# A change to a kernel

A Trainium2 kernel in raw Bass. Each change is traced through the code before it is run; then its result is given, and at the end why.

## The inputs

From the reference program:

~~~python
kernel_name = 'mk_gnn_resnorm_d2_gnn_r16_3ba587'
~~~

The reference program's inputs, by name, type and shape:

~~~text
x: float32 [625, 512]
src: int32 [20625]
dst: int32 [20625]
edge_type_2: int32 [20625]
L0_gnn_W: float32 [512, 512]
L0_gnn_b: float32 [512]
L0_gnn_gamma: float32 [512]
L0_gnn_beta: float32 [512]
L1_gnn_basis1: float32 [30, 512, 512]
L1_gnn_att1: float32 [2, 30]
L1_gnn_gate_w1: float32 [2, 512, 1]
L1_gnn_root1: float32 [512, 512]
L1_gnn_bias1: float32 [512]
L1_gnn_basis2: float32 [30, 512, 512]
L1_gnn_att2: float32 [2, 30]
L1_gnn_gate_w2: float32 [2, 512, 1]
L1_gnn_root2: float32 [512, 512]
L1_gnn_bias2: float32 [512]
~~~

## The kernel

This version passes the check below. Parts that the changes do not touch are left out, as marked.

~~~python
from contextlib import ExitStack
import numpy as np
import concourse.bass as bass
from concourse import mybir
F32 = mybir.dt.float32
F32R = mybir.dt.float32r
F16 = mybir.dt.float16
BF16 = mybir.dt.bfloat16
U16 = mybir.dt.uint16
I32 = mybir.dt.int32
ALU = mybir.AluOpType
ACT = mybir.ActivationFunctionType
AX = mybir.AxisListType
P = 128
N = 625
D = 512
E = 20625
NB = 30
R = 2
PC = 125
NC = N // PC
KC = D // P
N2 = N + 1
HALF = ((0, 320), (320, N2 - 320))
T = -(-E // P)
G = 6
NG = T // G
W = 32
WIN = R * W
BW = N - 1 + W
ROWS = T // 2
MAXW = -(-N // W)
assert T == NG * G and T == 2 * ROWS and G % 2 == 0
KB = 4
PB = NB * KB
CH = 8
SUB = 4
RING = 4
OH = 6
WBLK = 6
EPS = 1e-5
def gnn_block(nc, x, src, dst, etype, W0, b0, gamma, beta,
              basis1, att1, gate1, root1, bias1, basis2, att2, gate2, root2, bias2, out):
    ctx = ExitStack()
    def sem(name):
        return ctx.enter_context(nc.semaphore(name))
    def sb(name, shape, dt, scope=ctx):
        return scope.enter_context(nc.sbuf_tensor(name, shape, dt))
    def share(*phases):
        def length(tensors):
            return sum(int(np.prod(shape[1:])) * (2 if dt in (F16, BF16, U16) else 4) for _, shape, dt in tensors)
# ... lines 52 to 63 left out
    with ctx:
        reg_r = share([("basis_ring", [P, RING, SUB, D], F32)], [("res", [PC, NC, D], F32)])
        ring, res = reg_r["basis_ring"], reg_r["res"]
# ... lines 67 to 74 left out
        w0_raw, xw, rows_i, BB = (reg_b[n] for n in ("w0_raw", "xw", "rows_i", "BB"))
# ... lines 76 to 87 left out
        xT_full, xT_lo, xT_hi, z, AT, dinv_b, diag, root1_raw, x_sum, root1_lo, root1_hi, zg = (
            reg_z[n] for n in ("xT_full", "xT_lo", "xT_hi", "z", "AT", "dinv_b", "diag", "root1_raw", "x_sum", "root1_lo", "root1_hi", "zg"))
# ... lines 90 to 93 left out
        w0T_full, w0T_lo, w0T_hi, hf, r1T, root2_raw, root2_lo, root2_hi = (
            reg_q[n] for n in ("w0T_full", "w0T_lo", "w0T_hi", "hf", "r1T", "root2_raw", "root2_lo", "root2_hi"))
# ... lines 96 to 100 left out
        ident = sb("ident", [P, P], F32)
        ident16 = sb("ident16", [P, P], BF16)
        iota_f = sb("iota_f", [P, 640], F16)
        ones_r = sb("ones_r", [PC, P], F32R)
        ones_f = sb("ones_f", [P, P], F32)
# ... lines 106 to 111 left out
        attp = sb("attp", [PB, 2, R], F32)
        mask4 = sb("mask4", [PB, KB], F32)
        S = sb("S", [PB, 2, SUB, 32], F32)
        gw = sb("gw", [P, 2, KC, R], F32)
        gw_hl = sb("gw_hl", [P, 2, KC, 2, R], F32R)
        pair_sum = sb("pair_sum", [2 * R, R], F32)
# ... lines 118 to 129 left out
        psM = ctx.enter_context(nc.psum_tensor("psM", [P, 4, 512], F32))
        psE = ctx.enter_context(nc.psum_tensor("psE", [P, 2, 512], F32))
        psW = ctx.enter_context(nc.psum_tensor("psW", [P, 2, 512], F32))
        rows_set = sem("rows_set")
        edges_in, att_in = sem("edges_in"), sem("att_in")
        x_in, w0_in, small_in = sem("x_in"), sem("w0_in"), sem("small_in")
        root1_in, root2_in, bias2_in = sem("root1_in"), sem("root2_in"), sem("bias2_in")
        basis_in = [sem(f"basis_in{i}") for i in range(RING)]
        basis_used = sem("basis_used")
        w_hi, w_lo = sem("w_hi"), sem("w_lo")
        w_moved = [sem(f"w_moved{i}") for i in range(2)]
        consts = sem("consts")
# ... lines 142 to 144 left out
        ident_in = sem("ident_in")
# ... lines 146 to 156 left out
        in_lo, in_hi = sem("in_lo"), sem("in_hi")
# ... lines 158 to 175 left out
        def use(name, by):
            uses[name] = len(releaser)
            releaser.append(by)
# ... lines 179 to 194 left out
        NBB = -(-NC * R * NC // 4)
# ... lines 196 to 204 left out
        for L in range(2):
# ... lines 206 to 218 left out
        def bank(name):
            return psM[:, uses[name] % 4, :]
        def wait_full(eng, name):
            eng.wait_ge(main_full, uses[name] + 1)
        def release(ins, name, by):
            assert releaser[uses[name]] == by
            ins.then_inc(free_act if by == "act" else free_dve, 1)
        def wait_free(pe, name):
            before = uses[name] - 4
            if before >= 0:
                by = releaser[before]
                pe.wait_ge(free_act if by == "act" else free_dve, releaser[:before + 1].count(by))
        def natural(ap):
            return ap.rearrange("p (k c u) -> p c u k", k=KB, c=KC)
        def in_q(ap):
            return ap.rearrange("p (c u k) -> p c u k", k=KB, c=KC)
        def q_as_natural(ap):
            return ap.rearrange("p (c u k) -> p k c u", k=KB, c=KC)
        def w_block(L, kc):
            b = L * KC + kc
            return w03[:, b % WBLK] if b % WBLK < 4 else w45[:, b % WBLK - 4]
        FIRST_LATE = 2 * (WBLK - KC) + CH
        def edge_rows(eng, a, v):
            whole = E // (2 * P)
            eng.dma_start(rows_i[0:whole, a], v[0:whole * 2 * P].rearrange("(t h e) -> t h e", h=2, e=P)) \
                .then_inc(edges_in, 16)
            eng.dma_start(rows_i[whole:ROWS, a].rearrange("t h e -> t (h e)")[:, 0:E - whole * 2 * P],
                          v[whole * 2 * P:E].rearrange("(t e) -> t e", t=1)).then_inc(edges_in, 16)
        block = ctx.enter_context(nc.Block())
        @block.sync
        def _(sp):
            sp.wait_ge(rows_set, 3)
            edge_rows(sp, 1, dst)
            for L, a in enumerate((att1, att2)):
                for r in range(R):
                    sp.dma_start(attp[:, L, r], a[r].unsqueeze(1).broadcast_to([NB, KB]),
                                 allow_slow_non_contiguous=True).then_inc(att_in, 16)
            def load(n):
                L, c, g = n // (CH * SUB), n // SUB % CH, n % SUB
                if n >= RING:
                    sp.wait_ge(basis_used, n - RING + 1)
                rows = (basis1, basis2)[L].rearrange("b (k c j g) o -> (b k) c g j o", k=KB, c=CH, j=4, g=SUB)
                sp.dma_start(ring[0:PB, n % RING], rows[:, c, g]).then_inc(basis_in[n % RING], 16)
            def move(cc):
                L, c = cc // CH, cc % CH
                sp.wait_ge(w_lo, cc + 1)
                if L * KC + c // 2 >= WBLK:
                    sp.wait_ge(main_full, uses[("Z", 0, NC - 1, R - 1)] + 1)
                elif L * KC + c // 2 >= 4:
                    sp.wait_ge(adj_used, T)
                for r in range(R):
                    for j in range(4):
                        sp.dma_start(w_block(L, c // 2)[64 * (c % 2) + 16 * j:64 * (c % 2) + 16 * j + 16, r]
                                     .bitcast(F32),
                                     stage[32 * j + 16 * r:32 * j + 16 * r + 16, cc % 2].bitcast(F32)
                                     ).then_inc(w_moved[cc % 2], 16)
            for n in range(2 * CH * SUB):
                load(n)
                if n >= SUB and n % SUB == SUB - 1 and n // SUB <= FIRST_LATE:
                    move(n // SUB - 1)
            for cc in range(FIRST_LATE, 2 * CH):
                move(cc)
            for c in range(NC):
                sp.wait_ge(o_ready, c + 1)
                sp.dma_start(out.rearrange("(c p) o -> p c o", p=PC)[:, c], xs[:, c]).then_inc(out_done, 16)
            sp.wait_ge(out_done, 16 * NC)
        @block.gpsimd
        def _(pool):
            chained = [0]
            def link(ins):
                chained[0] += 1
                ins.then_inc(pchain, 1)
                pool.wait_ge(pchain, chained[0])
# ... lines 292 to 296 left out
            nc.gpsimd.affine_select(out=ident[:], in_=ident[:], compare_op=ALU.not_equal, fill=1.0, base=0,
                                    pattern=[[-1, P]], channel_multiplier=1).then_inc(consts, 1)
            nc.gpsimd.iota(iota_f[:], pattern=[[1, 640]], base=0, channel_multiplier=0,
                           allow_small_or_imprecise_dtypes=True).then_inc(consts, 1)
            nc.gpsimd.memset(mhalf[:], -0.5).then_inc(consts, 1)
            nc.gpsimd.memset(ones_f[:], 1.0).then_inc(consts, 1)
            nc.gpsimd.memset(BB[:, NC * R * N:].bitcast(F32), 0.0).then_inc(consts, 1)
            nc.gpsimd.memset(B[:], 0).then_inc(consts, 1)
            def diff(g):
                n = min(G, T - g * G)
                if g >= 2:
                    pool.wait_ge(win_ready, g - 1)
                nc.gpsimd.tensor_tensor(
                    oh_diff[:, g % 2, 0:n * WIN].rearrange("p (t w) -> p t w", t=n),
                    iota_f[:, 0:WIN].unsqueeze(1).broadcast_to([P, n, WIN]),
                    key[:, g * G:g * G + n].unsqueeze(2).broadcast_to([P, n, WIN]),
                    ALU.subtract).then_inc(diff_ready, 1)
            pool.wait_ge(consts, 6)
            pool.wait_ge(key_ready, 1)
            diff(0)
# ... lines 317 to 328 left out
            def small(dst_ap, src_ap):
                pool.dma_start(dst_ap, src_ap, allow_slow_non_contiguous=True).then_inc(small_in, 16)
# ... lines 331 to 338 left out
            def inverse_root(t, width, by=rstd_ready):
                nc.gpsimd.tensor_tensor(t, t, mhalf[0:t.shape[0], 0:width], ALU.pow).then_inc(by, 1)
# ... lines 341 to 361 left out
        def _(pe):
            last = [None]
            def mm3(o, l_hi, l_lo, r_hi, r_lo, start, stop):
                nc.tensor.matmul(o, l_hi, r_hi, start=start, stop=False)
                nc.tensor.matmul(o, l_hi, r_lo, start=False, stop=False)
                last[0] = nc.tensor.matmul(o, l_lo, r_hi, start=False, stop=stop)
            def done():
                last[0].then_inc(main_full, 1)
            def basis(cc):
                L = cc // CH
                if cc == 0:
                    pe.wait_ge(ident_in, 2)
                if cc >= 2:
                    pe.wait_ge(w_lo, cc - 1)
                for g in range(SUB):
                    n = cc * SUB + g
                    pe.wait_ge(basis_in[n % RING], 16 * (n // RING + 1))
                    for j in range(4):
                        m = nc.tensor.matmul(psW[32 * j:32 * j + 32, cc % 2, :], S[:, L, g, :],
                                             ring[0:PB, n % RING, j, :], start=(g == 0), stop=(g == SUB - 1))
                    m.then_inc(basis_used, 1)
            pe.wait_ge(consts, 4)
            pe.wait_ge(rows_ready, 1)
            for a in range(3):
                wait_free(pe, ("edge", a))
                for h in range(2):
                    last[0] = nc.tensor.transpose(bank(("edge", a))[:, h * ROWS:(h + 1) * ROWS], rows_f[:, a, h, :],
# ... lines 389 to 407 left out
            for k in range(KC):
                wait_free(pe, ("w0T", k))
                for o in range(KC):
                    last[0] = nc.tensor.transpose(bank(("w0T", k))[:, o * P:(o + 1) * P],
                                                  w0_raw[:, o, k * P:(k + 1) * P], ident[:])
                done()
            def xw_chunk(c):
                pe.wait_ge(in_lo, NC + KC)
                wait_free(pe, ("xw", c))
                for k in range(KC):
                    n = slice(c * PC, (c + 1) * PC)
                    mm3(bank(("xw", c))[0:PC, :], xT_hi[:, k, n], xT_lo[:, k, n], w0T_hi[:, k], w0T_lo[:, k],
                        k == 0, k == KC - 1)
                done()
            for g in range(NG):
                pe.wait_ge(win_ready, g + 1)
                if g >= 2:
                    pe.wait_ge(win_added, g - 1)
                n = min(G, T - g * G)
                for j in range(n):
# ... lines 428 to 430 left out
                        m = nc.tensor.matmul(psE[0:PC, g % 2, c * WIN:(c + 1) * WIN],
                                             oh_src[:, t % OH, c * PC:(c + 1) * PC],
                                             oh_win[:, g % 2, j * WIN:(j + 1) * WIN],
                                             start=(j == 0 and c == 0), stop=(j == n - 1 and c == NC - 1),
                                             skip_group_check=True)
                    m.then_inc(adj_used, 1)
                if g >= 12 and (g - 12) < NC:
                    xw_chunk(g - 12)
                if g % 4 == 3:
                    basis(g // 4)
            more = nc.values_load(more_i[0:1, 0:1], engines=[mybir.EngineType.PE], min_val=0, max_val=N // W)
            with pe.If(more > 0):
                with pe.Fori(0, more) as r:
                    with pe.Fori(0, T) as t:
                        pe.wait_ge(gen_ready, r * T + t + 1)
                        for c in range(NC):
                            m = nc.tensor.matmul(psE[0:PC, 0, c * WIN:(c + 1) * WIN], oh_src[:, 0, c * PC:(c + 1) * PC],
                                                 oh_win[:, 0, 0:WIN], start=(c == 0), stop=(c == NC - 1),
                                                 skip_group_check=True)
                        m.then_inc(gen_used, 1)
            basis(6)
            pe.wait_ge(at_ready, 1)
            wait_free(pe, "deg")
            for c in range(NC):
                for s in range(NC):
                    last[0] = nc.tensor.matmul(bank("deg")[0:PC, 2 * c:2 * c + 2], AT[:, s, c * PC:(c + 1) * PC],
                                               ones_r[:, 0:2], start=(s == 0), stop=(s == NC - 1))
            done()
            basis(7)
            pe.wait_ge(diag_ready, 1)
            for h, (c0, c1) in enumerate(((0, 4), (4, NC))):
                wait_free(pe, ("dinv", h))
                for c in range(c0, c1):
                    last[0] = nc.tensor.matmul(bank(("dinv", h))[:, (c - c0) * PC:(c - c0 + 1) * PC], ones_f[0:PC, :],
                                               diag[:, c, :], start=True, stop=True)
# ... lines 466 to 494 left out
                pe.wait_ge(x1_ready, c + 1)
                wait_free(pe, ("x1T", c))
                for k in range(KC):
                    last[0] = nc.tensor.transpose(bank(("x1T", c))[:, k * PC:(k + 1) * PC],
                                                  xs[:, c, k * P:(k + 1) * P], ident[0:PC, 0:PC])
                done()
            basis(10)
            pe.wait_ge(root_ready, KC)
            for f in range(KC):
                for h, (a, n) in enumerate(HALF):
                    wait_free(pe, ("root1", f, h))
                    if (f, h) == (0, 0):
                        pe.wait_ge(t_ready, NC)
                    for k in range(KC):
                        mm3(bank(("root1", f, h))[:, 0:n], root1_hi[:, k, f * P:(f + 1) * P], root1_lo[:, k, f * P:(f + 1) * P],
                            hlT[:, 0, k, a:a + n], hlT[:, 1, k, a:a + n], k == 0, k == KC - 1)
                    done()
            for cc in range(11, 14):
                basis(cc)
            def gates_and_z(L):
                if L == 1:
                    pe.wait_ge(t_ready, NC + 2 * KC)
                else:
                    pe.wait_ge(gw_ready, 1)
                for h, (a, n) in enumerate(HALF):
                    wait_free(pe, ("gate_rows", L, h))
                    for k in range(KC):
                        for i in range(2):
                            last[0] = nc.tensor.matmul(bank(("gate_rows", L, h))[0:2 * R, 0:n],
                                                       gw_hl[:, L, k].rearrange("p i r -> p (i r)"),
                                                       hlT[:, i, k, a:a + n], start=(k + i == 0),
                                                       stop=(k == KC - 1 and i == 1))
                    done()
                for b in range(2):
                    pe.wait_ge(w_moved[b], 128 * (CH // 2) * (L + 1))
                for c in range(NC):
                    n = slice(c * PC, (c + 1) * PC)
                    for r in range(R):
                        wait_free(pe, ("Z", L, c, r))
                        for k in range(KC):
                            w = w_block(L, k)
                            mm3(bank(("Z", L, c, r))[0:PC, :], hlT[:, 0, k, n], hlT[:, 1, k, n], w[:, r, 0], w[:, r, 1],
                                k == 0, k == KC - 1)
                        done()
                        if (c, r) == (0, 0):
                            pe.wait_ge(gate_rows_ready, 2 * (L + 1))
                            wait_free(pe, ("gate", L))
                            for d in range(NC):
                                last[0] = nc.tensor.matmul(bank(("gate", L))[0:PC, R * d:R * d + R],
                                                           gate_rows[:, d * PC:(d + 1) * PC], pair_sum[:],
                                                           start=True, stop=True)
                            done()
            gates_and_z(0)
            basis(14)
            for f in range(KC):
                for h, (a, n) in enumerate(HALF):
                    wait_free(pe, ("h", f, h))
                    for d in range(NC):
                        if f == 0 and h == 0:
                            pe.wait_ge(zg_ready, R * (d + 1))
                        for r in range(R):
                            at = (d * R + r) * N + a
                            for i in range(2):
                                last[0] = nc.tensor.matmul(bank(("h", f, h))[:, 0:n], zg[:, i, d, r, f * P:(f + 1) * P],
                                                           BB[:, at:at + n], start=(d + r + i == 0),
                                                           stop=(d == NC - 1 and r + i == 2))
                    done()
            basis(15)
            gates_and_z(1)
            for c in range(NC):
                wait_free(pe, ("out", c))
                if c == 0:
                    pe.wait_ge(root_ready, KC + 1)
                n = slice(c * PC, (c + 1) * PC)
# ... lines 569 to 581 left out
        def _(act):
# ... lines 583 to 588 left out
            def link(ins):
                chained[0] += 1
                ins.then_inc(achain, 1)
                act.wait_ge(achain, chained[0])
            def w_part(cc):
                act.wait_ge(basis_used, SUB * (cc + 1))
                if cc >= 2:
                    act.wait_ge(w_moved[cc % 2], 128 * (cc // 2))
                hi, full = stage[:, cc % 2, 0, :], psW[:, cc % 2, :]
                if cc < CH:
                    hi, full = in_q(hi), natural(full)
                nc.scalar.activation(hi, full, ACT.Copy).then_inc(w_hi, 1)
            def window(g):
                n = min(G, T - g * G) * WIN
                act.wait_ge(diff_ready, g + 1)
                link(nc.scalar.activation(oh_diff[:, g % 2, 0:n], oh_diff[:, g % 2, 0:n], ACT.Abs))
                if g >= 2:
                    act.wait_ge(adj_used, G * (g - 1))
                nc.scalar.activation(oh_win[:, g % 2, 0:n], oh_diff[:, g % 2, 0:n], ACT.Relu,
                                     bias=ones_f[:, 0:1], scale=-1.0).then_inc(win_ready, 1)
            def parts(full, hi, ps, name):
                wait_full(act, name)
                nc.scalar.activation(hi, ps, ACT.Copy).then_inc(achain, 1)
                chained[0] += 1
                ins = nc.scalar.activation(full, ps, ACT.Copy)
                ins.then_inc(achain, 1)
                chained[0] += 1
                act.wait_ge(achain, chained[0])
                act.sem_inc(free_act, 1)
                act.sem_inc(in_hi, 1)
            act.wait_ge(consts, 4)
            for c in range(NC):
                n = slice(c * PC, (c + 1) * PC)
# ... lines 622 to 624 left out
            window(1)
            for k in range(KC):
                parts(w0T_full[:, k, :], w0T_hi[:, k, :], bank(("w0T", k)), ("w0T", k))
            for g in range(NG):
                if g >= 2:
                    window(g)
                if g >= 14 and g - 14 < NC:
                    c = g - 14
                    wait_full(act, ("xw", c))
                    release(nc.scalar.activation(xw[:, c, :], bank(("xw", c))[0:PC, :], ACT.Copy), ("xw", c), "act")
                if g % 4 == 1 and g >= 5:
                    w_part(g // 4 - 1)
            w_part(6)
            act.wait_ge(free_act, releaser[:uses[("xw", NC - 1)] + 1].count("act"))
            act.wait_ge(dinv_ready, 1)
            for c in range(NC):
                nc.scalar.activation(z[:, 0, c, :], xw[:, c, :], ACT.Copy, scale=dinv_p[:, c:c + 1]).then_inc(z_hi, 1)
            w_part(7)
            act.wait_ge(z_ready, NC)
            for b in range(NBB):
                n = min(4, NC * R * NC - 4 * b)
                wait_full(act, ("bb", b))
                release(nc.scalar.activation(BB[:, 4 * b * PC:(4 * b + n) * PC].rearrange("p (b n) -> p b n", b=n),
                                             bank(("bb", b)).bitcast(U16)[0:PC, 0:n * P]
# ... lines 649 to 655 left out
            for k in range(KC):
                nc.scalar.activation(in_q(root1_hi[:, k]), natural(root1_raw[:, k]), ACT.Copy).then_inc(root_hi, 1)
            w_part(9)
            for c in range(NC):
                wait_full(act, ("x1T", c))
                nc.scalar.activation(hlT[:, 0, :, c * PC:(c + 1) * PC],
                                     bank(("x1T", c))[:, 0:KC * PC].rearrange("p (k n) -> p k n", k=KC),
                                     ACT.Copy).then_inc(t_hi, 1)
            w_part(10)
            act.wait_ge(small_in, small_total)
            for f in range(KC):
                for h, (a, n) in enumerate(HALF):
                    wait_full(act, ("root1", f, h))
                    n = min(n, N - a)
                    release(nc.scalar.activation(r1T[:, f, a:a + n], bank(("root1", f, h))[:, 0:n], ACT.Identity,
                                                 bias=bias1_q[:, f:f + 1]), ("root1", f, h), "act")
            for cc in range(11, 14):
                w_part(cc)
            def gates_and_z(L):
                for h, (a, n) in enumerate(HALF):
                    wait_full(act, ("gate_rows", L, h))
                    ins = nc.scalar.activation(gate_rows[:, a:a + n], bank(("gate_rows", L, h))[0:2 * R, 0:n], ACT.Copy)
                    link(ins)
                    act.sem_inc(free_act, 1)
                    act.sem_inc(gate_rows_ready, 1)
                wait_full(act, ("gate", L))
                ins = nc.scalar.activation(gate[:, L].rearrange("p c r -> p (c r)"), bank(("gate", L))[0:PC, 0:R * NC],
                                           ACT.Sigmoid)
                link(ins)
                act.sem_inc(free_act, 1)
                act.sem_inc(gate_ready, 1)
                for c in range(NC):
                    for r in range(R):
                        wait_full(act, ("Z", L, c, r))
                        nc.scalar.activation(zg[:, 0, c, r, :], bank(("Z", L, c, r))[0:PC, :], ACT.Copy,
                                             scale=gate[:, L, c, r:r + 1]).then_inc(zg_hi, 1)
            gates_and_z(0)
            w_part(14)
            for f in range(KC):
                for h, (a, n) in enumerate(HALF):
                    n = min(n, N - a)
                    act.wait_ge(h_sum, 2 * f + h + 1)
                    nc.scalar.activation(hlT[:, 0, f, a:a + n], r1T[:, f, a:a + n], ACT.Relu).then_inc(t_hi, 1)
            w_part(15)
            act.wait_ge(root2_in, 16 * KC)
            nc.scalar.activation(root2_hi[:], root2_raw[:], ACT.Copy).then_inc(root_hi, 1)
            gates_and_z(1)
        @block.vector
        def _(dve):
            chained = [0]
            def link(ins):
                chained[0] += 1
                ins.then_inc(vchain, 1)
                dve.wait_ge(vchain, chained[0])
            v = nc.vector
            dve.wait_ge(edges_in, 16 * 6)
            link(v.tensor_copy(rows_f[:], rows_i[:]))
            dve.sem_inc(rows_ready, 1)
            for i, op in enumerate((ALU.min, ALU.max)):
                last = v.tensor_reduce(mm[:, i:i + 1], rows_f[:, 1].rearrange("t h e -> t (h e)"), AX.X, op)
            last.then_inc(minmax_ready, 1)
            dve.wait_ge(consts, 6)
            for a in range(3):
                wait_full(dve, ("edge", a))
# ... lines 720 to 740 left out
                                 edgeT[:, 1, :].rearrange("p (g t) -> p g t", t=G),
                                 base_b[:].unsqueeze(2).broadcast_to([P, NG, G]), ALU.subtract))
            link(v.tensor_scalar(key[:], key2[:], float(W), 1000.0, ALU.is_ge, ALU.mult))
            link(v.tensor_tensor(key[:], key[:], key2[:], ALU.add))
            link(v.tensor_tensor(key[:], key[:], edgeT[:, 2, :], ALU.add))
            dve.sem_inc(key_ready, 1)
            def setup():
                v.tensor_copy(ident16[:], ident[:]).then_inc(ident_in, 1)
                v.tensor_copy(ones_r[:], ones_f[0:PC, :])
                link(v.tensor_reduce(mask4[:], ident[0:PB, 0:PB].rearrange("p (b k) -> p k b", k=KB), AX.X, ALU.add))
                dve.wait_ge(att_in, 16 * 2 * R)
                link(v.memset(S[:], 0.0))
                for L in range(2):
                    for g in range(SUB):
                        for r in range(R):
                            last = v.tensor_scalar(S[:, L, g, 16 * r + 4 * g:16 * r + 4 * g + 4], mask4[:],
                                                   attp[:, L, r:r + 1], None, ALU.mult)
                last.then_inc(ident_in, 1)
                v.tensor_reduce(pair_sum[:], ident[0:2 * R, 0:2 * R].rearrange("p (i r) -> p r i", r=R), AX.X, ALU.add)
            def w_part(cc):
                dve.wait_ge(w_hi, cc + 1)
                lo, full, hi = stage[:, cc % 2, 1, :], psW[:, cc % 2, :], stage[:, cc % 2, 0, :].bitcast(F32)
                if cc < CH:
                    lo, full, hi = in_q(lo), natural(full), in_q(hi)
                v.tensor_tensor(lo, full, hi, ALU.subtract).then_inc(w_lo, 1)
            def add_window(g):
                at = nc.values_load(base_i[0:1, g:g + 1], engines=[mybir.EngineType.DVE], min_val=0, max_val=N - 1)
                dve.wait_ge(adj_used, min(T, G * (g + 1)))
                to = B[:, :, :, bass.ds(at, W)]
                link(v.tensor_tensor(to, to, psE[0:PC, g % 2, 0:NC * WIN].rearrange("p (c t w) -> p c t w", c=NC, t=R),
                                     ALU.add))
                dve.sem_inc(win_added, 1)
            for t in range(T):
                if t >= OH:
                    dve.wait_ge(adj_used, t - OH + 1)
                v.tensor_scalar(oh_src[:, t % OH, 0:N2], iota_f[:, 0:N2], edgeT[:, 0, t:t + 1], None, ALU.is_equal) \
                    .then_inc(src_ready, 1)
                if t == 2 * G - 1:
                    setup()
                if t % G == G // 2 and t > G:
                    add_window(t // G - 1)
                if t % (4 * G) == 2 * G - 2 and t > 4 * G:
                    w_part(t // (4 * G) - 1)
            add_window(NG - 2) if (T - 1) % G < G // 2 else None
            add_window(NG - 1)
            more = nc.values_load(more_i[0:1, 0:1], engines=[mybir.EngineType.DVE], min_val=0, max_val=N // W)
            with dve.If(more > 0):
                ROUND = 8
                v.tensor_copy(tile_f[:].rearrange("p (g t) -> p g t", t=G),
                              gmm[0:1, 0, :].unsqueeze(2).broadcast_to([1, NG, G])).then_inc(round_step, 1)
                dve.wait_ge(round_step, 1)
                with dve.Fori(0, more) as r:
# ... lines 793 to 805 left out
                    with dve.Fori(0, T) as t:
# ... lines 807 to 814 left out
                        v.tensor_tensor(to, to, psE[0:PC, 0, 0:NC * WIN]
                                        .rearrange("p (c t w) -> p c t w", c=NC, t=R), ALU.add).then_inc(gen_added, 1)
                        dve.wait_ge(gen_added, r * T + t + 1)
            v.tensor_tensor(AT[:], B[:, :, 0, 0:N2], B[:, :, 1, 0:N2], ALU.add).then_inc(vchain, 1)
            chained[0] += 1
            dve.wait_ge(vchain, chained[0])
            for c in range(NC):
                d = AT[:, c, c * PC:(c + 1) * PC]
                last = v.tensor_tensor(d, d.bitcast(F32), ident[0:PC, 0:PC], ALU.add)
            last.then_inc(at_ready, 1)
            w_part(6)
            wait_full(dve, "deg")
            link(v.tensor_copy(deg[:], bank("deg")[0:PC, 0:2 * NC:2]))
            dve.sem_inc(free_dve, 1)
            dve.sem_inc(deg_ready, 1)
            dve.wait_ge(dinv_ready, 1)
            for c in range(NC):
                last = v.tensor_scalar(diag[:, c, :], ident[0:PC, 0:PC], dinv_p[:, c:c + 1], None, ALU.mult)
# ... lines 833 to 836 left out
                        ("dinv", h), "dve")
            for c in range(NC):
                dve.wait_ge(z_hi, c + 1)
                v.scalar_tensor_tensor(out=z[:, 1, c, :], in0=xw[:, c, :], scalar=dinv_p[:, c:c + 1],
                                       in1=z[:, 0, c, :].bitcast(F32), op0=ALU.mult, op1=ALU.subtract) \
                    .then_inc(z_ready, 1)
            w_part(7)
            for f in range(KC):
                for h, (a, n) in enumerate(HALF):
                    n = min(n, N - a)
                    wait_full(dve, ("agg0", f, h))
                    link(v.tensor_tensor(hf[:, f, a:a + n], bank(("agg0", f, h))[:, 0:n], dinv_b[:, a:a + n], ALU.mult))
                    dve.sem_inc(free_dve, 1)
# ... lines 850 to 864 left out
            def statistics(c, full):
                link(v.bn_stats(lst[:, c, :], full))
                link(v.bn_aggr(lag[:, c, :], lst[:, c, :]))
                v.tensor_scalar(lrs[:, c:c + 1], lag[:, c, 1:2], EPS, None, ALU.add).then_inc(var_ready, 1)
            def normalise(L, c, full, ready):
                dve.wait_ge(rstd_ready, 2 + L * NC + c)
                v.tensor_scalar(xs[:, c, :], full, lag[:, c, 0:1], lrs[:, c:c + 1], ALU.subtract, ALU.mult) \
                    .then_inc(ready, 1)
# ... lines 873 to 891 left out
                n = slice(c * PC, (c + 1) * PC)
                ins = v.tensor_tensor(hlT[:, 1, :, n], bank(("x1T", c))[:, 0:KC * PC].rearrange("p (k n) -> p k n", k=KC),
                                      hlT[:, 0, :, n].bitcast(F32), ALU.subtract)
                link(ins)
                dve.sem_inc(free_dve, 1)
                dve.sem_inc(t_ready, 1)
            w_part(10)
            link(v.tensor_copy(gw_hl[:, :, :, 0], gw[:]))
            v.tensor_tensor(gw_hl[:, :, :, 1], gw[:], gw_hl[:, :, :, 0].bitcast(F32), ALU.subtract).then_inc(gw_ready, 1)
            for cc in range(11, 14):
                w_part(cc)
            def z_parts(L):
                dve.wait_ge(gate_ready, L + 1)
                for c in range(NC):
                    for r in range(R):
                        u = (L * NC + c) * R + r
                        dve.wait_ge(zg_hi, u + 1)
                        link(v.scalar_tensor_tensor(out=zg[:, 1, c, r, :], in0=bank(("Z", L, c, r))[0:PC, :],
                                                    scalar=gate[:, L, c, r:r + 1], in1=zg[:, 0, c, r, :].bitcast(F32),
                                                    op0=ALU.mult, op1=ALU.subtract))
                        dve.sem_inc(free_dve, 1)
                        dve.sem_inc(zg_ready, 1)
            z_parts(0)
            w_part(14)
            for f in range(KC):
                for h, (a, n) in enumerate(HALF):
                    n = min(n, N - a)
                    wait_full(dve, ("h", f, h))
                    t = r1T[:, f, a:a + n]
                    link(v.tensor_tensor(t, t, bank(("h", f, h))[:, 0:n], ALU.add))
                    dve.sem_inc(free_dve, 1)
                    dve.sem_inc(h_sum, 1)
                    dve.wait_ge(t_hi, NC + 2 * f + h + 1)
                    v.scalar_tensor_tensor(out=hlT[:, 1, f, a:a + n], in0=t, scalar=0.0,
                                           in1=hlT[:, 0, f, a:a + n].bitcast(F32), op0=ALU.max, op1=ALU.subtract) \
                        .then_inc(t_ready, 1)
            w_part(15)
            dve.wait_ge(root_hi, KC + 1)
            v.tensor_tensor(root2_lo[:], root2_raw[:], root2_hi[:].bitcast(F32), ALU.subtract).then_inc(root_ready, 1)
            z_parts(1)
            dve.wait_ge(bias2_in, 16)
            dve.wait_ge(basis_used, 2 * CH * SUB)
            for c in range(NC):
                t = res[:, c, :].rearrange("p (k c u) -> p k c u", k=KB, c=KC)
# ... lines 936 to 945 left out
_INS = ["x", "src", "dst", "edge_type_2", "L0_gnn_W", "L0_gnn_b", "L0_gnn_gamma", "L0_gnn_beta",
        "L1_gnn_basis1", "L1_gnn_att1", "L1_gnn_gate_w1", "L1_gnn_root1", "L1_gnn_bias1",
        "L1_gnn_basis2", "L1_gnn_att2", "L1_gnn_gate_w2", "L1_gnn_root2", "L1_gnn_bias2"]
def kernel(**inputs):
# ... lines 950 to 953 left out
    for name in _INS:
        a = np.ascontiguousarray(inputs[name])
        arrays[f"in_{name}_dram"] = a
        args.append(nc.dram_tensor(f"in_{name}_dram", a.shape, mybir.dt.from_np(a.dtype), kind="ExternalInput").ap())
    out = nc.dram_tensor("out_0_dram", (N, D), F32, kind="ExternalOutput").ap()
# ... lines 959 to 962 left out
~~~

## The check

Each version is built for the chip and then run in the instruction-level simulator with its race detector on. The run must end, and the outputs must be finite and agree with the reference within bounds. A version can fail by a data race, a semaphore race, a deadlock, NaN or inf, wrong values, a read of memory that it has not written, or a refusal by the build. The simulator fills memory that was never written with NaN and refuses most reads of bytes that still belong to an earlier tile.

## Change 1, to the kernel above

~~~diff
--- before.py
+++ after.py
@@ -36,7 +36,7 @@
 CH = 8
 SUB = 4
 RING = 4
-OH = 6
+OH = 10
 WBLK = 6
 EPS = 1e-5
 def gnn_block(nc, x, src, dst, etype, W0, b0, gamma, beta,
@@ -237,6 +237,7 @@
         def w_block(L, kc):
             b = L * KC + kc
             return w03[:, b % WBLK] if b % WBLK < 4 else w45[:, b % WBLK - 4]
+        LEAD = 2
         FIRST_LATE = 2 * (WBLK - KC) + CH
         def edge_rows(eng, a, v):
             whole = E // (2 * P)
@@ -274,10 +275,13 @@
                                      ).then_inc(w_moved[cc % 2], 16)
             for n in range(2 * CH * SUB):
                 load(n)
-                if n >= SUB and n % SUB == SUB - 1 and n // SUB <= FIRST_LATE:
-                    move(n // SUB - 1)
-            for cc in range(FIRST_LATE, 2 * CH):
-                move(cc)
+                if n % SUB == SUB - 1:
+                    if 0 < n // SUB <= FIRST_LATE:
+                        move(n // SUB - 1)
+                    elif n // SUB > FIRST_LATE + 1:
+                        move(n // SUB - 2)
+            move(2 * CH - 2)
+            move(2 * CH - 1)
             for c in range(NC):
                 sp.wait_ge(o_ready, c + 1)
                 sp.dma_start(out.rearrange("(c p) o -> p c o", p=PC)[:, c], xs[:, c]).then_inc(out_done, 16)
@@ -367,19 +371,20 @@
                 last[0] = nc.tensor.matmul(o, l_lo, r_hi, start=False, stop=stop)
             def done():
                 last[0].then_inc(main_full, 1)
+            def basis_part(n):
+                cc, g = n // SUB, n % SUB
+                if n == 0:
+                    pe.wait_ge(ident_in, 2)
+                if g == 0 and cc >= 2:
+                    pe.wait_ge(w_lo, cc - 1)
+                pe.wait_ge(basis_in[n % RING], 16 * (n // RING + 1))
+                for j in range(4):
+                    m = nc.tensor.matmul(psW[32 * j:32 * j + 32, cc % 2, :], S[:, cc // CH, g, :],
+                                         ring[0:PB, n % RING, j, :], start=(g == 0), stop=(g == SUB - 1))
+                m.then_inc(basis_used, 1)
             def basis(cc):
-                L = cc // CH
-                if cc == 0:
-                    pe.wait_ge(ident_in, 2)
-                if cc >= 2:
-                    pe.wait_ge(w_lo, cc - 1)
-                for g in range(SUB):
-                    n = cc * SUB + g
-                    pe.wait_ge(basis_in[n % RING], 16 * (n // RING + 1))
-                    for j in range(4):
-                        m = nc.tensor.matmul(psW[32 * j:32 * j + 32, cc % 2, :], S[:, L, g, :],
-                                             ring[0:PB, n % RING, j, :], start=(g == 0), stop=(g == SUB - 1))
-                    m.then_inc(basis_used, 1)
+                for n in range(cc * SUB, (cc + 1) * SUB):
+                    basis_part(n)
             pe.wait_ge(consts, 4)
             pe.wait_ge(rows_ready, 1)
             for a in range(3):
@@ -411,14 +416,17 @@
                     last[0] = nc.tensor.transpose(bank(("w0T", k))[:, o * P:(o + 1) * P],
                                                   w0_raw[:, o, k * P:(k + 1) * P], ident[:])
                 done()
-            def xw_chunk(c):
-                pe.wait_ge(in_lo, NC + KC)
-                wait_free(pe, ("xw", c))
-                for k in range(KC):
-                    n = slice(c * PC, (c + 1) * PC)
-                    mm3(bank(("xw", c))[0:PC, :], xT_hi[:, k, n], xT_lo[:, k, n], w0T_hi[:, k], w0T_lo[:, k],
-                        k == 0, k == KC - 1)
-                done()
+            def xw_part(i):
+                c, k = i // KC, i % KC
+                n = slice(c * PC, (c + 1) * PC)
+                if k == 0:
+                    pe.wait_ge(in_lo, NC + KC)
+                    wait_free(pe, ("xw", c))
+                mm3(bank(("xw", c))[0:PC, :], xT_hi[:, k, n], xT_lo[:, k, n], w0T_hi[:, k], w0T_lo[:, k],
+                    k == 0, k == KC - 1)
+                if k == KC - 1:
+                    done()
+            basis(0)
             for g in range(NG):
                 pe.wait_ge(win_ready, g + 1)
                 if g >= 2:
@@ -434,10 +442,12 @@
                                              start=(j == 0 and c == 0), stop=(j == n - 1 and c == NC - 1),
                                              skip_group_check=True)
                     m.then_inc(adj_used, 1)
-                if g >= 12 and (g - 12) < NC:
-                    xw_chunk(g - 12)
-                if g % 4 == 3:
-                    basis(g // 4)
+                if g >= NG - NC * KC:
+                    xw_part(g - (NG - NC * KC))
+                if g >= LEAD:
+                    basis_part(SUB + g - LEAD)
+            for n in range(SUB + NG - LEAD, 2 * CH * SUB // 2):
+                basis_part(n)
             more = nc.values_load(more_i[0:1, 0:1], engines=[mybir.EngineType.PE], min_val=0, max_val=N // W)
             with pe.If(more > 0):
                 with pe.Fori(0, more) as r:
@@ -448,7 +458,6 @@
                                                  oh_win[:, 0, 0:WIN], start=(c == 0), stop=(c == NC - 1),
                                                  skip_group_check=True)
                         m.then_inc(gen_used, 1)
-            basis(6)
             pe.wait_ge(at_ready, 1)
             wait_free(pe, "deg")
             for c in range(NC):
@@ -456,7 +465,6 @@
                     last[0] = nc.tensor.matmul(bank("deg")[0:PC, 2 * c:2 * c + 2], AT[:, s, c * PC:(c + 1) * PC],
                                                ones_r[:, 0:2], start=(s == 0), stop=(s == NC - 1))
             done()
-            basis(7)
             pe.wait_ge(diag_ready, 1)
             for h, (c0, c1) in enumerate(((0, 4), (4, NC))):
                 wait_free(pe, ("dinv", h))
@@ -498,7 +506,6 @@
                     last[0] = nc.tensor.transpose(bank(("x1T", c))[:, k * PC:(k + 1) * PC],
                                                   xs[:, c, k * P:(k + 1) * P], ident[0:PC, 0:PC])
                 done()
-            basis(10)
             pe.wait_ge(root_ready, KC)
             for f in range(KC):
                 for h, (a, n) in enumerate(HALF):
@@ -509,8 +516,7 @@
                         mm3(bank(("root1", f, h))[:, 0:n], root1_hi[:, k, f * P:(f + 1) * P], root1_lo[:, k, f * P:(f + 1) * P],
                             hlT[:, 0, k, a:a + n], hlT[:, 1, k, a:a + n], k == 0, k == KC - 1)
                     done()
-            for cc in range(11, 14):
-                basis(cc)
+            basis(10)
             def gates_and_z(L):
                 if L == 1:
                     pe.wait_ge(t_ready, NC + 2 * KC)
@@ -544,8 +550,10 @@
                                                            gate_rows[:, d * PC:(d + 1) * PC], pair_sum[:],
                                                            start=True, stop=True)
                             done()
+                    if L == 0 and c == 2:
+                        basis(11)
             gates_and_z(0)
-            basis(14)
+            basis(12)
             for f in range(KC):
                 for h, (a, n) in enumerate(HALF):
                     wait_free(pe, ("h", f, h))
@@ -559,7 +567,8 @@
                                                            BB[:, at:at + n], start=(d + r + i == 0),
                                                            stop=(d == NC - 1 and r + i == 2))
                     done()
-            basis(15)
+                if f < 3:
+                    basis(13 + f)
             gates_and_z(1)
             for c in range(NC):
                 wait_free(pe, ("out", c))
@@ -628,18 +637,21 @@
             for g in range(NG):
                 if g >= 2:
                     window(g)
-                if g >= 14 and g - 14 < NC:
-                    c = g - 14
+                c = (g - (NG - NC * KC) - KC - 1) // KC
+                if c >= 0 and g % KC == NG % KC:
                     wait_full(act, ("xw", c))
                     release(nc.scalar.activation(xw[:, c, :], bank(("xw", c))[0:PC, :], ACT.Copy), ("xw", c), "act")
-                if g % 4 == 1 and g >= 5:
-                    w_part(g // 4 - 1)
+                if g % 4 == 3:
+                    w_part(g // 4)
+            for c in range(NC - 1, NC):
+                wait_full(act, ("xw", c))
+                release(nc.scalar.activation(xw[:, c, :], bank(("xw", c))[0:PC, :], ACT.Copy), ("xw", c), "act")
             w_part(6)
+            w_part(7)
             act.wait_ge(free_act, releaser[:uses[("xw", NC - 1)] + 1].count("act"))
             act.wait_ge(dinv_ready, 1)
             for c in range(NC):
                 nc.scalar.activation(z[:, 0, c, :], xw[:, c, :], ACT.Copy, scale=dinv_p[:, c:c + 1]).then_inc(z_hi, 1)
-            w_part(7)
             act.wait_ge(z_ready, NC)
             for b in range(NBB):
                 n = min(4, NC * R * NC - 4 * b)
@@ -661,7 +673,6 @@
                 nc.scalar.activation(hlT[:, 0, :, c * PC:(c + 1) * PC],
                                      bank(("x1T", c))[:, 0:KC * PC].rearrange("p (k n) -> p k n", k=KC),
                                      ACT.Copy).then_inc(t_hi, 1)
-            w_part(10)
             act.wait_ge(small_in, small_total)
             for f in range(KC):
                 for h, (a, n) in enumerate(HALF):
@@ -669,8 +680,7 @@
                     n = min(n, N - a)
                     release(nc.scalar.activation(r1T[:, f, a:a + n], bank(("root1", f, h))[:, 0:n], ACT.Identity,
                                                  bias=bias1_q[:, f:f + 1]), ("root1", f, h), "act")
-            for cc in range(11, 14):
-                w_part(cc)
+            w_part(10)
             def gates_and_z(L):
                 for h, (a, n) in enumerate(HALF):
                     wait_full(act, ("gate_rows", L, h))
@@ -689,14 +699,17 @@
                         wait_full(act, ("Z", L, c, r))
                         nc.scalar.activation(zg[:, 0, c, r, :], bank(("Z", L, c, r))[0:PC, :], ACT.Copy,
                                              scale=gate[:, L, c, r:r + 1]).then_inc(zg_hi, 1)
+                    if L == 0 and c == 3:
+                        w_part(11)
             gates_and_z(0)
-            w_part(14)
+            w_part(12)
             for f in range(KC):
                 for h, (a, n) in enumerate(HALF):
                     n = min(n, N - a)
                     act.wait_ge(h_sum, 2 * f + h + 1)
                     nc.scalar.activation(hlT[:, 0, f, a:a + n], r1T[:, f, a:a + n], ACT.Relu).then_inc(t_hi, 1)
-            w_part(15)
+                if f < 3:
+                    w_part(13 + f)
             act.wait_ge(root2_in, 16 * KC)
             nc.scalar.activation(root2_hi[:], root2_raw[:], ACT.Copy).then_inc(root_hi, 1)
             gates_and_z(1)
@@ -708,6 +721,19 @@
                 ins.then_inc(vchain, 1)
                 dve.wait_ge(vchain, chained[0])
             v = nc.vector
+            dve.wait_ge(consts, 4)
+            v.tensor_copy(ident16[:], ident[:]).then_inc(ident_in, 1)
+            v.tensor_copy(ones_r[:], ones_f[0:PC, :])
+            link(v.tensor_reduce(mask4[:], ident[0:PB, 0:PB].rearrange("p (b k) -> p k b", k=KB), AX.X, ALU.add))
+            dve.wait_ge(att_in, 16 * 2 * R)
+            link(v.memset(S[:], 0.0))
+            for L in range(2):
+                for g in range(SUB):
+                    for r in range(R):
+                        last = v.tensor_scalar(S[:, L, g, 16 * r + 4 * g:16 * r + 4 * g + 4], mask4[:],
+                                               attp[:, L, r:r + 1], None, ALU.mult)
+            last.then_inc(ident_in, 1)
+            v.tensor_reduce(pair_sum[:], ident[0:2 * R, 0:2 * R].rearrange("p (i r) -> p r i", r=R), AX.X, ALU.add)
             dve.wait_ge(edges_in, 16 * 6)
             link(v.tensor_copy(rows_f[:], rows_i[:]))
             dve.sem_inc(rows_ready, 1)
@@ -744,19 +770,6 @@
             link(v.tensor_tensor(key[:], key[:], key2[:], ALU.add))
             link(v.tensor_tensor(key[:], key[:], edgeT[:, 2, :], ALU.add))
             dve.sem_inc(key_ready, 1)
-            def setup():
-                v.tensor_copy(ident16[:], ident[:]).then_inc(ident_in, 1)
-                v.tensor_copy(ones_r[:], ones_f[0:PC, :])
-                link(v.tensor_reduce(mask4[:], ident[0:PB, 0:PB].rearrange("p (b k) -> p k b", k=KB), AX.X, ALU.add))
-                dve.wait_ge(att_in, 16 * 2 * R)
-                link(v.memset(S[:], 0.0))
-                for L in range(2):
-                    for g in range(SUB):
-                        for r in range(R):
-                            last = v.tensor_scalar(S[:, L, g, 16 * r + 4 * g:16 * r + 4 * g + 4], mask4[:],
-                                                   attp[:, L, r:r + 1], None, ALU.mult)
-                last.then_inc(ident_in, 1)
-                v.tensor_reduce(pair_sum[:], ident[0:2 * R, 0:2 * R].rearrange("p (i r) -> p r i", r=R), AX.X, ALU.add)
             def w_part(cc):
                 dve.wait_ge(w_hi, cc + 1)
                 lo, full, hi = stage[:, cc % 2, 1, :], psW[:, cc % 2, :], stage[:, cc % 2, 0, :].bitcast(F32)
@@ -775,12 +788,10 @@
                     dve.wait_ge(adj_used, t - OH + 1)
                 v.tensor_scalar(oh_src[:, t % OH, 0:N2], iota_f[:, 0:N2], edgeT[:, 0, t:t + 1], None, ALU.is_equal) \
                     .then_inc(src_ready, 1)
-                if t == 2 * G - 1:
-                    setup()
                 if t % G == G // 2 and t > G:
                     add_window(t // G - 1)
-                if t % (4 * G) == 2 * G - 2 and t > 4 * G:
-                    w_part(t // (4 * G) - 1)
+                if t % (4 * G) == 3 * G + 2:
+                    w_part(t // (4 * G))
             add_window(NG - 2) if (T - 1) % G < G // 2 else None
             add_window(NG - 1)
             more = nc.values_load(more_i[0:1, 0:1], engines=[mybir.EngineType.DVE], min_val=0, max_val=N // W)
@@ -823,6 +834,7 @@
                 last = v.tensor_tensor(d, d.bitcast(F32), ident[0:PC, 0:PC], ALU.add)
             last.then_inc(at_ready, 1)
             w_part(6)
+            w_part(7)
             wait_full(dve, "deg")
             link(v.tensor_copy(deg[:], bank("deg")[0:PC, 0:2 * NC:2]))
             dve.sem_inc(free_dve, 1)
@@ -840,7 +852,6 @@
                 v.scalar_tensor_tensor(out=z[:, 1, c, :], in0=xw[:, c, :], scalar=dinv_p[:, c:c + 1],
                                        in1=z[:, 0, c, :].bitcast(F32), op0=ALU.mult, op1=ALU.subtract) \
                     .then_inc(z_ready, 1)
-            w_part(7)
             for f in range(KC):
                 for h, (a, n) in enumerate(HALF):
                     n = min(n, N - a)
@@ -895,11 +906,9 @@
                 link(ins)
                 dve.sem_inc(free_dve, 1)
                 dve.sem_inc(t_ready, 1)
-            w_part(10)
             link(v.tensor_copy(gw_hl[:, :, :, 0], gw[:]))
             v.tensor_tensor(gw_hl[:, :, :, 1], gw[:], gw_hl[:, :, :, 0].bitcast(F32), ALU.subtract).then_inc(gw_ready, 1)
-            for cc in range(11, 14):
-                w_part(cc)
+            w_part(10)
             def z_parts(L):
                 dve.wait_ge(gate_ready, L + 1)
                 for c in range(NC):
@@ -911,8 +920,10 @@
                                                     op0=ALU.mult, op1=ALU.subtract))
                         dve.sem_inc(free_dve, 1)
                         dve.sem_inc(zg_ready, 1)
+                    if L == 0 and c == 3:
+                        w_part(11)
             z_parts(0)
-            w_part(14)
+            w_part(12)
             for f in range(KC):
                 for h, (a, n) in enumerate(HALF):
                     n = min(n, N - a)
@@ -925,7 +936,8 @@
                     v.scalar_tensor_tensor(out=hlT[:, 1, f, a:a + n], in0=t, scalar=0.0,
                                            in1=hlT[:, 0, f, a:a + n].bitcast(F32), op0=ALU.max, op1=ALU.subtract) \
                         .then_inc(t_ready, 1)
-            w_part(15)
+                if f < 3:
+                    w_part(13 + f)
             dve.wait_ge(root_hi, KC + 1)
             v.tensor_tensor(root2_lo[:], root2_raw[:], root2_hi[:].bitcast(F32), ALU.subtract).then_inc(root_ready, 1)
             z_parts(1)
~~~

### Trace

1. Hunks in order.
- `OH` 6→10: `oh_src` slots and the DVE throttle on `adj_used`.
- `LEAD = 2` added.
- SP: `move` is rescheduled among the loads (ring, `w_moved`, `stage`).
- PE: `basis` is split into `basis_part` (psW, `basis_used`, `w_lo`); `xw_chunk` becomes `xw_part` (psM banks, `main_full`).
- PE: `basis(0)` goes before the edge loop; basis 1 to 7 are spread through it and its tail; basis 10 to 15 move later.
- ACT: the `xw` copies get a new schedule; `w_part` calls move.
- DVE: the setup block moves to the front; `w_part` calls move.

2. Constants. T = ceil(20625/128) = 162, so NG = 27. NC = 5, KC = 4, NC*KC = 20, NG − 20 = 7.

3. DVE setup at the front. It reads `ident` and `ones_f` behind `dve.wait_ge(consts, 4)`. The four increments are ident, iota, mhalf and ones_f in Pool order; the two later ones concern BB and B, which setup does not touch. `attp` is covered by `att_in >= 64`, four DMAs of 16 each, so only the full total satisfies it. S is zeroed through `link` before the `tensor_scalar` writes. SP issues the att DMAs without waiting on DVE, only on `rows_set`. The later `dve.wait_ge(consts, 6)` remains. No cycle here.

4. `oh_src`. DVE slot t%10 at t = 10 waits `adj_used >= 1`; at t = 161 it waits 152, which covers t = 151, the previous holder. `add_window(0)` at t = 9 waits `adj_used` 6, and its src tiles 0 to 5 are already issued. The slot reuse is ordered. The declaration of `oh_src` is left out (partly left out: kernel, share), so its space cannot be summed.

5. Does the interleaved basis deadlock inside the loop? PE at g issues n = g + 2: g = 2 gives n = 4, g = 6 gives n = 8, g = 26 gives n = 28; the tail `range(29, 32)` gives 29 to 31. All of 4..31 appear once, after 0..3.
- n = 8 waits `w_lo >= 1`. ACT does `w_part(0)` after `window(3)`, which needs `adj_used` 12; DVE does it at t = 20, which needs `adj_used` 11. PE has reached both by the end of g = 1.
- Middle, n = 16 at g = 14 waits `w_lo >= 3`. ACT `w_part(2)` comes at g = 11: `window(11)` needs `adj_used` 60 (PE through g = 9) and `basis_used` 12 (n = 11 at g = 9). DVE's is at t = 68, needing 59. Met.
- Last, n = 28 at g = 26 waits `w_lo >= 6`: ACT `w_part(5)` at g = 23 needs `basis_used` 24 (n = 23 at g = 21) and `w_moved[1] >= 256` (moves 1 and 3; move 3 follows load 19). DVE's is at t = 140. Met.

6. PE `xw_part`. i = g − 7, so chunk c has k = 0 at g = 7 + 4c and `done()` at g = 10, 14, 18, 22, 26. All five chunks are computed. Each accumulation spans four steps in one psM bank, while the edge and basis products go to psE and psW, so the accumulation bits of that bank are untouched in between. `main_full` counts follow the order of uses, since no other `done()` lies between.

7. ACT's consumer of those chunks:
`c = (g - (NG - NC * KC) - KC - 1) // KC`, that is (g − 12)//4, with `g % KC == NG % KC`, that is g%4 == 3.
- g = 3, 7, 11: −9//4 = −3, −5//4 = −2, −1//4 = −1; skipped by `c >= 0`.
- g = 15: 3//4 = 0.
- g = 19: 7//4 = 1.
- g = 23: 11//4 = 2.
- g = 27 would give 15//4 = 3, but the loop ends at g = 26.
After the loop, `for c in range(NC - 1, NC)` runs c = 4 only. Is chunk 3 taken anywhere else? The old statement `g >= 14 and g - 14 < NC` is removed, and the printed ACT code holds no other copy into `xw`. So chunk 3 is never copied and its `release` never issued: four `free_act` increments for five chunks.

8. What waits for it? After `w_part(6)` and `w_part(7)`, ACT executes `act.wait_ge(free_act, releaser[:uses[("xw", NC - 1)] + 1].count("act"))`. The count includes all five xw uses, whose releaser is "act" by the assertion in `release`. Each use released by ACT gives one increment of `free_act`: `parts` one, xw one each. Could a later increment fill in the missing one? `free_act` is raised by ACT instructions, and every later one stands behind this same wait in ACT's own stream. `w_part` raises only `w_hi`. The semaphore stays one short and ACT never gets past the wait.

9. Does ACT reach that wait? `wait_full(act, ("xw", 4))` is met after PE g = 26; xw 4's `wait_free` concerns the use four back, xw 0, released at g = 15. `w_part(6)` needs `basis_used` 28 and `w_moved[0]` 384 (moves 0, 2, 4); `w_part(7)` needs `basis_used` 32 and `w_moved[1]` 384 (moves 1, 3, 5). Move 5 comes after load 27 and waits `w_lo` 6, met at t = 140. These complete, so ACT arrives and stops there. `z_hi` is then never raised, and DVE stops in `dve.wait_ge(z_hi, c + 1)` if it gets that far. A PE bank wait that counts xw 3's release can stop PE as well.

10. The dynamic pass over extra edges changes nothing: it raises no `free_act`.

11. SP tail, for completeness. FIRST_LATE = 12: n = 51 gives move 11, n = 55 none, n = 59 move 12, n = 63 move 13, then 14 and 15. Every move occurs once. Move 12 waits on the last Z of layer 0, and loads up to 59 need `basis_used` 56, reached by `basis(13)` after the first h feature. `w_part(13)` needs only moves through 11. No added cycle.

12. Later basis placements. `basis(11)` after c = 2 of Z 0 needs `w_lo` 10, from part 9; ACT and DVE take part 11 after their c = 3, in the same order. `basis(13 + f)` for f = 0..2 is matched by both consumers. psW reuse stays two chunks apart behind `w_lo`. This closes.

13. Weighing. The new DVE front block, slot depth, basis spread and SP moves show no fault in the printed lines; the space for `OH = 10` remains unseen. The missing drain of chunk 3 holds on every schedule: ACT waits on its own semaphore for an increment it never issues. The unwritten `xw[:, 3]` would be read only behind that wait on ACT, or behind `z_hi` on DVE, so the stop precedes any stale read. Forecast: the run hangs at ACT's `free_act` wait.

Verdict before the run: it deadlocks (chance of passing: 2 in 100).

### Result

The version deadlocked.

~~~text
DeadlockException: Deadlock detected!
simulate(): machine quiescent with 11 timeline(s) still parked — deadlock:
  Core 0: ACT waits for an instruction of its own.
  The program has branches, so an instruction said to be still to come may never run.
  Core 0: ACT is stuck at I-3305 (EventSemaphore, just before kernel.py:654): free_act (Sem126) is 13 and must be >= 14. ACT I-3313 (Activation, kernel.py:659) would add 1, but comes 7 instructions after this wait, on the same engine; 26 more instructions would add to it.
  Core 0: PE is stuck at I-1893 (EventSemaphore, just before kernel.py:481): free_act (Sem126) is 13 and must be >= 14. ACT I-3313 (Activation, kernel.py:659) would add 1, but comes 7 instructions after I-3305, where ACT is stuck; 26 more instructions would add to it.
  Core 0: PL is stuck at I-460 (DMACopy, kernel.py:349): main_full (Sem125) is 22 and must be >= 30. PE I-1907 (Matmult, kernel.py:481) would add 1, but comes 10 instructions after I-1893, where PE is stuck; 77 more instructions would add to it.
  Core 0: DVE is s
~~~

## Trying a fix

Steps 7 and 8 of the trace found this fault: the message's ACT wait at kernel.py:654, `free_act` 13 against 14, lacks xw chunk 3's release. PE's wait for 14 at kernel.py:481 lacks the same increment. The tail loop must also drain chunk 3.

~~~diff
--- before.py
+++ after.py
@@ -644,5 +644,5 @@
                 if g % 4 == 3:
                     w_part(g // 4)
-            for c in range(NC - 1, NC):
+            for c in range(NC - 2, NC):
                 wait_full(act, ("xw", c))
                 release(nc.scalar.activation(xw[:, c, :], bank(("xw", c))[0:PC, :], ACT.Copy), ("xw", c), "act")
~~~

The loop drains chunks 0, 1 and 2 at g = 15, 19 and 23, and the tail now drains 3 and 4 in bank order, so `free_act` reaches 14. PE finishes chunk 3 at g = 22 and chunk 4 at g = 26 without needing chunk 3's release, so no new cycle appears. The risk is the unexercised later half, with its moved basis parts and left-out lines; its printed waits close when counted, which weighs towards a pass. Chance of passing: 83 in 100.

The patched version passed the check.

The pass confirms that `free_act` gets its missing increment and that the later half, with its moved basis parts, holds in the simulator; the version was not run on a chip. The patch cures the fault: all five chunks are copied and released. Chunk 3 is now drained after ACT's last `window(g)` and `w_part(5)`. Dropping `- 1` in ACT's index, giving c = 0 to 3 at g = 11, 15, 19, 23, is another place; untested.

## Why change 1 failed

The deciding rule comes from the code and the message: a wait cannot be met by increments that its own engine issues only afterwards. Before the change `g >= 14 and g - 14 < NC` took all five chunks at g = 14 to 18, inside the loop. A chip would hang too (not run). Each engine has its own instruction stream and synchronises only through semaphores, per the Trainium skill's architecture page.

The trace in hindsight. The forecast made before the first run was right. Steps 7 and 8 decided it and hold. Step 9's "can stop PE as well" is confirmed by PE's own entry in the message. The predicted `z_hi` stop of DVE is not shown. Step 4 left the space for `OH = 10` open, with the declaration left out; the patched version keeps that value and passes, so it fits. The same pass clears the changed basis, move and setup schedules in the simulator. One detail of step 1 is false: `basis(15)` moves earlier, not later, since it used to follow the whole h loop and now runs after f = 2. It does not touch the verdict.

To carry over. When a consumer inside a shared loop is rescheduled with a modulus and a division, list every trip it admits and the chunk it yields, up to the last trip and the tail. Then compare the number of releases with the count that a later wait expects.
